# A change to a kernel

A Trainium2 kernel in Tile for eight cores. Each change is traced through the code before it is run; then its result is given, and at the end why.

## The inputs

From the reference program:

~~~python
kernel_name = 'mk_prb_d1_jaxref_r4_728603'
~~~

The reference program's inputs, by name, type and shape, before any split over the cores:

~~~text
L0_attn_x: bfloat16 [16, 1024, 256]
L0_attn_log_A: bfloat16 [256, 32]
L0_attn_B_w: bfloat16 [32, 256]
L0_attn_B_b: bfloat16 [32]
L0_attn_C_w: bfloat16 [32, 256]
L0_attn_C_b: bfloat16 [32]
L0_attn_D_skip: bfloat16 [256]
L0_attn_dt_w: bfloat16 [256, 256]
L0_attn_dt_b: bfloat16 [256]
L0_ffn_wg: bfloat16 [256, 8]
L0_ffn_w1: bfloat16 [8, 256, 1024]
L0_ffn_b1: bfloat16 [8, 1024]
L0_ffn_w2: bfloat16 [8, 1024, 256]
L0_ffn_b2: bfloat16 [8, 256]
~~~

## The kernel

This version passes the check below. Lines that stand in the diff are not repeated here, as marked.

~~~python
import numpy as np
import concourse.bass as bass
import concourse.tile as tile
from concourse import mybir
from concourse.kernels.custom_comms.mesh import tile_mesh_allgather_device
BF = mybir.dt.bfloat16
F32 = mybir.dt.float32
I32 = mybir.dt.int32
U32 = mybir.dt.uint32
ACTF = mybir.ActivationFunctionType
OP = mybir.AluOpType
AX = mybir.AxisListType
NCORE = 8
S = 1024
D = 256
NST = 32
E = 8
H = 1024
NT = 16
CAP = 4096
NSLOT_T = 39
NG = 4
GN = NST // NG
def input_shard_spec():
    return {"L0_attn_x": (("core_a", "core_b", "hbm"), None, None)}
def kernel(tc: tile.TileContext, ins: dict, outs: list) -> None:
    nc = tc.nc
    x = ins["L0_attn_x"]
    out = outs[0]
    groups = [list(range(NCORE))]
    eye = np.eye(128, dtype=np.float32)
    ident_d = nc.inline_tensor(eye, name="c_ident")
    upper_d = nc.inline_tensor(np.triu(np.ones((128, 128), np.float32), 1), name="c_upper")
    sel_d = nc.inline_tensor(
        np.kron(np.eye(8, dtype=np.float32), np.ones((1, 128), np.float32)), name="c_sel"
    )
    iota8_d = nc.inline_tensor(np.arange(8, dtype=np.float32)[None, :], name="c_iota8")
    iotaj_d = nc.inline_tensor(
        np.repeat(np.arange(40, dtype=np.float32), 8)[None, :], name="c_iotaj"
    )
    before_d = nc.inline_tensor(np.tril(np.ones((8, 8), np.float32), -1), name="c_before")
    from contextlib import ExitStack
    with ExitStack() as stk:
        cst = stk.enter_context(tc.tile_pool(name="cst", bufs=1))
        big = stk.enter_context(tc.tile_pool(name="big", bufs=1))
        tmp = stk.enter_context(tc.tile_pool(name="tmp", bufs=2))
        rep = stk.enter_context(tc.tile_pool(name="rep", bufs=GN + 4))
        lop = stk.enter_context(tc.tile_pool(name="lop", bufs=3))
        ysp = stk.enter_context(tc.tile_pool(name="ysp", bufs=2 * NG + 2))
        ffp = stk.enter_context(tc.tile_pool(name="ffp", bufs=2))
        dr = stk.enter_context(tc.tile_pool(name="dr", bufs=1, space=bass.MemoryType.DRAM))
        psU = stk.enter_context(tc.psum_pool(name="psU", bufs=2))
        psY = stk.enter_context(tc.psum_pool(name="psY", bufs=1))
        psM = stk.enter_context(tc.psum_pool(name="psM", bufs=2))
        def mtile(shape, dt=F32):
            return psM.tile(shape, dt, name="m", tag="m")
        nc.scalar.preload_act_table_set("natural_log_exp_and_others")
        x_sb = big.tile([128, NT, D], BF, name="x_sb")
        for s in range(2):
            for q in range(2):
                eng = nc.sync if q == 0 else nc.scalar
                lo = s * 8 + q * 4
                eng.dma_start(
                    out=x_sb[:, lo : lo + 4, :],
                    in_=x[s, q * 512 : (q + 1) * 512, :].rearrange("(i p) d -> p i d", p=128),
                )
        ident = cst.tile([128, 128], BF, name="ident")
# ... lines 68 to 75 stand in the diff
        nc.sync.dma_start(out=iotaj[:], in_=iotaj_d[0:1, :].rearrange("o (j e) -> o j e", e=8))
        pid = nc.sync.partition_id()
        before = cst.tile([128, 8], F32, name="before")
        nc.sync.dma_start(
            out=before[:],
            in_=before_d[bass.ds(pid, 1), :].partition_broadcast(128).rearrange("p o e -> p (o e)"),
        )
        ones = cst.tile([128, 128], BF, name="ones")
        nc.vector.memset(ones[:], 1.0)
        dtw = tmp.tile([128, 2, D], BF, name="dtw", bufs=1)
        nc.scalar.dma_start(out=dtw[:], in_=ins["L0_attn_dt_w"][:, :].rearrange("(k p) d -> p k d", p=128))
        bcw = tmp.tile([64, D], BF, name="bcw", bufs=1)
        nc.scalar.dma_start(out=bcw[0:32, :], in_=ins["L0_attn_B_w"][:, :])
        nc.scalar.dma_start(out=bcw[32:64, :], in_=ins["L0_attn_C_w"][:, :])
        wg = cst.tile([128, 2, E], BF, name="wg")
        nc.sync.dma_start(out=wg[:], in_=ins["L0_ffn_wg"][:, :].rearrange("(k p) e -> p k e", p=128))
        dtb = cst.tile([128, 2], BF, name="dtb")
        nc.sync.dma_start(out=dtb[:], in_=ins["L0_attn_dt_b"][:].rearrange("(k p) -> p k", p=128))
        dsk = cst.tile([128, 2], BF, name="dsk")
        nc.sync.dma_start(out=dsk[:], in_=ins["L0_attn_D_skip"][:].rearrange("(k p) -> p k", p=128))
        cb = cst.tile([32, 1], BF, name="cb")
        nc.sync.dma_start(out=cb[:], in_=ins["L0_attn_C_b"][:].rearrange("(p o) -> p o", o=1))
        bb = cst.tile([128, NST], BF, name="bb")
        nc.sync.dma_start(
            out=bb[:],
            in_=ins["L0_attn_B_b"][:].rearrange("(o n) -> o n", o=1).partition_broadcast(128).rearrange("p o n -> p (o n)"),
        )
        logA = tmp.tile([128, 2, NST], BF, name="logA", bufs=1)
        nc.sync.dma_start(out=logA[:], in_=ins["L0_attn_log_A"][:, :].rearrange("(k p) n -> p k n", p=128))
        negA = cst.tile([128, 2, NST], F32, name="negA")
        nc.scalar.activation(negA[:], logA[:], ACTF.Exp)
        nc.vector.tensor_scalar(negA[:], negA[:], -1.0, None, OP.mult)
        dtb_f = cst.tile([128, 2], F32, name="dtb_f")
        nc.vector.tensor_copy(dtb_f[:], dtb[:])
        cb_f = cst.tile([32, 1], F32, name="cb_f")
        nc.vector.tensor_copy(cb_f[:], cb[:])
        eps = cst.tile([128, 1], F32, name="eps")
        nc.vector.memset(eps[:], 1e-5)
        wT = cst.tile([128, 2, D], BF, name="wT")
        bcT = cst.tile([128, 2, 64], BF, name="bcT")
        pt = mtile([128, 2, D], BF)
        for k in range(2):
            for m in range(2):
                nc.tensor.transpose(pt[:, k, m * 128 : (m + 1) * 128], dtw[:, m, k * 128 : (k + 1) * 128], ident[:])
        nc.scalar.copy(wT[:], pt[:])
        pt = mtile([128, 2, 64], BF)
        for k in range(2):
            nc.tensor.transpose(pt[:, k, :], bcw[:, k * 128 : (k + 1) * 128], ident[0:64, 0:64])
        nc.scalar.copy(bcT[:], pt[:])
        diagD = cst.tile([128, 2, 128], BF, name="diagD")
        dsk_f = cst.tile([128, 2], F32, name="dsk_f")
        nc.vector.tensor_copy(dsk_f[:], dsk[:])
        for k in range(2):
            nc.vector.tensor_scalar(diagD[:, k, :], ident[:], dsk_f[:, k : k + 1], None, OP.mult)
        mv = cst.tile([128, NT, 2], F32, name="mv")
# ... lines 131 to 223 stand in the diff
                out=dg[:],
                in_=b_sb[:, s * 8 : (s + 1) * 8, n : n + 1].to_broadcast([128, 8, 128]),
                pattern=[[0, 8], [1, 128]],
                compare_op=OP.is_equal,
                fill=0.0,
# ... lines 229 to 239 stand in the diff
                    lhsT=wTok[:, s * 8 + j, hf * 128 : (hf + 1) * 128],
                    rhs=dg[:, j, :],
# ... lines 242 to 277 stand in the diff
                    nc.tensor.matmul(
                        pl[:, j, :], lhsT=xT[:, k, j * 128 : (j + 1) * 128], rhs=wg[:, k, :], start=k == 0, stop=k == 1
# ... lines 280 to 319 stand in the diff
                nx = tmp.tile([128, NT, 2 * E], F32, name="cum%d" % (lv % 2), bufs=1)
# ... lines 321 to 428 stand in the diff
            nc.scalar.copy(o[:], p[:])
# ... lines 430 to 493 stand in the diff
~~~

## The check

Each version is built for the chip and then run in the instruction-level simulator with its race detector on. The run must end, and the outputs must be finite and agree with the reference within bounds. A version can fail by a data race, a semaphore race, a deadlock, NaN or inf, wrong values, a read of memory that it has not written, or a refusal by the build. The simulator fills memory that was never written with NaN and refuses most reads of bytes that still belong to an earlier tile. Tile gives a tile its slot at its first write; tiles of one tag take their slots in the order in which the code first writes them, while other ready work may be reordered; a deadlock over slots is found when the kernel is built.

## Change 1, to the kernel above

~~~diff
--- before.py
+++ after.py
@@ -68,8 +68,9 @@
         nc.gpsimd.dma_start(out=ident[:], in_=ident_d[:, :])
         upper = cst.tile([128, 128], BF, name="upper")
         nc.gpsimd.dma_start(out=upper[:], in_=upper_d[:, :])
-        sel = cst.tile([8, 1024], BF, name="sel")
-        nc.gpsimd.dma_start(out=sel[:], in_=sel_d[:, :])
+        sel = cst.tile([128, 1024], BF, name="sel")
+        nc.vector.memset(sel[:], 0.0)
+        nc.gpsimd.dma_start(out=sel[0:8, :], in_=sel_d[:, :])
         iota8 = cst.tile([128, 8], F32, name="iota8")
         nc.sync.dma_start(out=iota8[:], in_=iota8_d[0:1, :].partition_broadcast(128).rearrange("p o e -> p (o e)"))
         iotaj = cst.tile([1, 40, 8], F32, name="iotaj")
@@ -131,93 +132,97 @@
         rstd = cst.tile([128, NT], F32, name="rstd")
         xn = big.tile([128, NT, D], BF, name="xn")
         xnT = big.tile([128, 2, NT * 128], BF, name="xnT")
-        def layer_norm(s):
-            for i in range(s * 8, s * 8 + 8):
+        def stats(lo, hi):
+            for i in range(lo, hi):
                 st = tmp.tile([128, nc.vector.BN_STATS_DIM], F32, name="bnst", bufs=4)
                 nc.vector.bn_stats(st[:], x_sb[:, i, :])
                 nc.vector.bn_aggr(mv[:, i, :], st[:])
-            sl = slice(s * 8, s * 8 + 8)
             lv = tmp.tile([128, 8], F32, name="lv")
-            nc.scalar.activation(lv[:], mv[:, sl, 1], ACTF.Ln, bias=eps[:])
-            nc.scalar.activation(rstd[:, sl], lv[:], ACTF.Exp, scale=-0.5)
-            for i in range(s * 8, s * 8 + 8):
+            nc.scalar.activation(lv[:, 0 : hi - lo], mv[:, lo:hi, 1], ACTF.Ln, bias=eps[:])
+            nc.scalar.activation(rstd[:, lo:hi], lv[:, 0 : hi - lo], ACTF.Exp, scale=-0.5)
+        def normalise(lo, hi):
+            for i in range(lo, hi):
                 nc.vector.tensor_scalar(
                     xn[:, i, :], x_sb[:, i, :], mv[:, i, 0:1], rstd[:, i : i + 1], OP.subtract, OP.mult
                 )
-            for k in range(2):
-                p = mtile([128, 1024], BF)
-                for j in range(8):
+        def flip(dst, src, lo):
+            p = mtile([128, 2, 512], BF)
+            for k in range(2):
+                for j in range(4):
                     nc.tensor.transpose(
-                        p[:, j * 128 : (j + 1) * 128], xn[:, s * 8 + j, k * 128 : (k + 1) * 128], ident[:]
+                        p[:, k, j * 128 : (j + 1) * 128], src[:, lo + j, k * 128 : (k + 1) * 128], ident[:]
                     )
-                nc.scalar.copy(xnT[:, k, s * 1024 : (s + 1) * 1024], p[:])
+            nc.scalar.copy(dst[:, :, lo * 128 : (lo + 4) * 128], p[:])
         dt = big.tile([128, 2, NT * 128], F32, name="dt")
         wTok = big.tile([128, NT, D], BF, name="wTok")
         b_sb = big.tile([128, NT, NST], BF, name="b_sb")
-        c_dram = dr.tile([2, NST, S], BF, name="c_dram")
-        def project(s):
-            cols = slice(s * 1024, (s + 1) * 1024)
-            for hf in range(2):
-                z = psU.tile([128, 1024], F32, name="z", tag="u")
-                for nb in range(2):
-                    for k in range(2):
-                        nc.tensor.matmul(
-                            z[:, nb * 512 : (nb + 1) * 512],
-                            lhsT=wT[:, k, hf * 128 : (hf + 1) * 128],
-                            rhs=xnT[:, k, s * 1024 + nb * 512 : s * 1024 + (nb + 1) * 512],
-                            start=k == 0,
-                            stop=k == 1,
-                        )
-                a = lop.tile([128, 1024], F32, name="sp_a", tag="abar")
-                nc.scalar.activation(a[:], z[:], ACTF.Abs, bias=dtb_f[:, hf : hf + 1])
-                nc.scalar.activation(a[:], a[:], ACTF.Exp, scale=-1.0)
-                nc.scalar.activation(a[:], a[:], ACTF.Ln, bias=1.0)
-                r = lop.tile([128, 1024], F32, name="sp_r", tag="abar")
+        c_dram = [dr.tile([NST, S], BF, name="c_dram%d" % s) for s in range(2)]
+        def proj_bc(s):
+            pb = mtile([128, 8, NST])
+            for j in range(8):
+                for k in range(2):
+                    nc.tensor.matmul(
+                        pb[:, j, :],
+                        lhsT=xnT[:, k, s * 1024 + j * 128 : s * 1024 + (j + 1) * 128],
+                        rhs=bcT[:, k, 0:32],
+                        start=k == 0,
+                        stop=k == 1,
+                    )
+            nc.vector.tensor_tensor(
+                b_sb[:, s * 8 : (s + 1) * 8, :], pb[:],
+                bb[:].unsqueeze(1).to_broadcast([128, 8, NST]), OP.add,
+            )
+            c_sb = tmp.tile([32, 1024], BF, name="c_sb", bufs=1)
+            for nb in range(2):
+                pc = mtile([32, 512])
+                for k in range(2):
+                    nc.tensor.matmul(
+                        pc[:],
+                        lhsT=bcT[:, k, 32:64],
+                        rhs=xnT[:, k, s * 1024 + nb * 512 : s * 1024 + (nb + 1) * 512],
+                        start=k == 0,
+                        stop=k == 1,
+                    )
+                nc.vector.tensor_scalar(
+                    c_sb[:, nb * 512 : (nb + 1) * 512], pc[:], cb_f[:, 0:1], None, OP.add
+                )
+            nc.sync.dma_start(out=c_dram[s][:, :], in_=c_sb[:])
+        def proj_dt(s, hf, nb):
+            c0 = s * 1024 + nb * 512
+            cols = slice(c0, c0 + 512)
+            z = mtile([128, 512])
+            for k in range(2):
+                nc.tensor.matmul(
+                    z[:], lhsT=wT[:, k, hf * 128 : (hf + 1) * 128], rhs=xnT[:, k, cols], start=k == 0, stop=k == 1
+                )
+            a = tmp.tile([128, 512], F32, name="sp_a")
+            r = tmp.tile([128, 512], F32, name="sp_r")
+            nc.scalar.activation(a[:], z[:], ACTF.Abs, bias=dtb_f[:, hf : hf + 1])
+            if s == 0:
                 nc.vector.tensor_scalar(r[:], z[:], dtb_f[:, hf : hf + 1], 0.0, OP.add, OP.max)
-                eng = nc.vector if s == 0 else nc.gpsimd
-                eng.tensor_tensor(dt[:, hf, cols], r[:], a[:], OP.add)
-                w = lop.tile([128, 1024], BF, name="w", tag="h")
-                eng.tensor_tensor(w[:], dt[:, hf, cols], xnT[:, hf, cols], OP.mult)
-                p = mtile([128, 8, 128], BF)
-                for j in range(8):
-                    nc.tensor.transpose(p[:, j, :], w[:, j * 128 : (j + 1) * 128], ident[:])
-                nc.scalar.copy(wTok[:, s * 8 : (s + 1) * 8, hf * 128 : (hf + 1) * 128], p[:])
-                if hf == 0:
-                    pb = mtile([128, 8, NST])
-                    for j in range(8):
-                        for k in range(2):
-                            nc.tensor.matmul(
-                                pb[:, j, :],
-                                lhsT=xnT[:, k, s * 1024 + j * 128 : s * 1024 + (j + 1) * 128],
-                                rhs=bcT[:, k, 0:32],
-                                start=k == 0,
-                                stop=k == 1,
-                            )
-                    nc.vector.tensor_tensor(
-                        b_sb[:, s * 8 : (s + 1) * 8, :], pb[:],
-                        bb[:].unsqueeze(1).to_broadcast([128, 8, NST]), OP.add,
-                    )
-                    c_sb = tmp.tile([32, 1024], BF, name="c_sb")
-                    for nb in range(2):
-                        pc = mtile([32, 512])
-                        for k in range(2):
-                            nc.tensor.matmul(
-                                pc[:],
-                                lhsT=bcT[:, k, 32:64],
-                                rhs=xnT[:, k, s * 1024 + nb * 512 : s * 1024 + (nb + 1) * 512],
-                                start=k == 0,
-                                stop=k == 1,
-                            )
-                        nc.vector.tensor_scalar(
-                            c_sb[:, nb * 512 : (nb + 1) * 512], pc[:], cb_f[:, 0:1], None, OP.add
-                        )
-                    nc.sync.dma_start(out=c_dram[s, :, :], in_=c_sb[:])
+            else:
+                nc.scalar.activation(r[:], z[:], ACTF.Relu, bias=dtb_f[:, hf : hf + 1])
+            nc.scalar.activation(a[:], a[:], ACTF.Exp, scale=-1.0)
+            nc.scalar.activation(a[:], a[:], ACTF.Ln, bias=1.0)
+            eng = nc.vector if s == 0 else nc.gpsimd
+            eng.tensor_tensor(dt[:, hf, cols], r[:], a[:], OP.add)
+            w = tmp.tile([128, 512], BF, name="w")
+            eng.tensor_tensor(w[:], dt[:, hf, cols], xnT[:, hf, cols], OP.mult)
+            return w
+        def proj_w(s, hf, nb, w):
+            p = mtile([128, 4, 128], BF)
+            for j in range(4):
+                nc.tensor.transpose(p[:, j, :], w[:, j * 128 : (j + 1) * 128], ident[:])
+            lo = s * 8 + nb * 4
+            nc.scalar.copy(wTok[:, lo : lo + 4, hf * 128 : (hf + 1) * 128], p[:])
         y_parts = {}
+        reps = {}
+        cost = {"P": 0.0, "D": 0.0}
         def rep_tiles(s, n):
             cr = rep.tile([128, 1024], BF, name="cr")
             nc.sync.dma_start(
                 out=cr[:],
-                in_=c_dram[s, n : n + 1, :].partition_broadcast(128).rearrange("p o t -> p (o t)"),
+                in_=c_dram[s][n : n + 1, :].partition_broadcast(128).rearrange("p o t -> p (o t)"),
             )
             dg = rep.tile([128, 8, 128], BF, name="dg")
             nc.gpsimd.affine_select(
@@ -229,11 +234,23 @@
                 base=0,
                 channel_multiplier=-1,
             )
-            return cr, dg
-        def unit(s, hf, n, cr, dg, y, first, last, on_dve):
-            ab = lop.tile([128, 1024], F32, name="ab", tag="abar")
-            nc.scalar.activation(ab[:], dt[:, hf, s * 1024 : (s + 1) * 1024], ACTF.Exp, scale=negA[:, hf, n : n + 1])
+            cost["P"] += 1.05
+            reps[s, n] = cr, dg
+        units = [
+            (s, g, hf, g * GN + q)
+            for s in range(2) for g in range(NG) for hf in range(2) for q in range(GN)
+        ]
+        NU = len(units)
+        ab, uu, hh, hcs, ys_ps = {}, {}, {}, {}, {}
+        def emit_a(i):
+            s, g, hf, n = units[i]
+            t = lop.tile([128, 1024], F32, name="ab", tag="abar", bufs=4)
+            nc.scalar.activation(t[:], dt[:, hf, s * 1024 : (s + 1) * 1024], ACTF.Exp, scale=negA[:, hf, n : n + 1])
+            ab[i] = t
+        def emit_u(i):
+            s, g, hf, n = units[i]
             u = psU.tile([128, 1024], F32, name="u", tag="u")
+            dg = reps[s, n][1]
             for j in range(8):
                 nc.tensor.matmul(
                     u[:, j * 128 : (j + 1) * 128],
@@ -242,36 +259,54 @@
                     start=True,
                     stop=True,
                 )
-            h = lop.tile([128, 1024], BF, name="h", tag="h")
-            nc.vector.tensor_tensor_scan(h[:], ab[:], u[:], 0.0, OP.mult, OP.add)
-            hc = lop.tile([128, 1024], BF, name="hc", tag="hc")
-            (nc.vector if on_dve else nc.gpsimd).tensor_tensor(hc[:], h[:], cr[:], OP.mult)
+            uu[i] = u
+        def emit_s(i):
+            h = lop.tile([128, 1024], BF, name="h", tag="h", bufs=4)
+            nc.vector.tensor_tensor_scan(h[:], ab.pop(i)[:], uu.pop(i)[:], 0.0, OP.mult, OP.add)
+            hh[i] = h
+            cost["D"] += 2.19
+        def emit_h(i, eng):
+            s, g, hf, n = units[i]
+            hc = lop.tile([128, 1024], BF, name="hc", tag="hc", bufs=4)
+            eng.tensor_tensor(hc[:], hh.pop(i)[:], reps[s, n][0][:], OP.mult)
+            hcs[i] = hc
+        def emit_n(i):
+            s, g, hf, n = units[i]
+            q = n - g * GN
+            if q == 0:
+                ys_ps[0] = [psY.tile([128, 512], F32, name="y%d" % nb) for nb in range(2)]
+            hc = hcs.pop(i)
             for nb in range(2):
                 nc.tensor.matmul(
-                    y[:, nb * 512 : (nb + 1) * 512], lhsT=ident[:], rhs=hc[:, nb * 512 : (nb + 1) * 512],
-                    start=first, stop=last,
-                )
+                    ys_ps[0][nb][:], lhsT=ident[:], rhs=hc[:, nb * 512 : (nb + 1) * 512],
+                    start=q == 0, stop=q == GN - 1,
+                )
+            if q == GN - 1:
+                ys = ysp.tile([128, 1024], BF, name="ys")
+                for nb in range(2):
+                    nc.scalar.copy(ys[:, nb * 512 : (nb + 1) * 512], ys_ps[0][nb][:])
+                y_parts[s, hf, g] = ys
         gate = cst.tile([128, NT, 2], F32, name="gate")
         slot = cst.tile([128, NT, 2], I32, name="slot")
         te = cst.tile([1, 40], I32, name="te")
         xd = dr.tile([40 * 128, D], BF, name="xd")
         od = dr.tile([40 * 128, D], BF, name="od")
-        def router():
+        R = {}
+        sh = [128, NT, E]
+        sh4 = [128, NT, 2, E]
+        def r_tile(name, shape, dt_=F32):
+            R[name] = tmp.tile(shape, dt_, name="r_" + name, bufs=1)
+            return R[name]
+        def router_0():
             zero = ffp.tile([128, 1024], BF, name="zero", tag="hT")
-            nc.vector.memset(zero[:], 0.0)
+            nc.gpsimd.memset(zero[:], 0.0)
             nc.sync.dma_start(
                 out=xd[:, :].rearrange("(a p b) d -> p a (b d)", p=128, b=4),
                 in_=zero[:].unsqueeze(1).to_broadcast([128, 10, 1024]),
             )
-            xT = tmp.tile([128, 2, NT * 128], BF, name="xT", bufs=1)
-            for s in range(2):
-                for k in range(2):
-                    p = mtile([128, 1024], BF)
-                    for j in range(8):
-                        nc.tensor.transpose(
-                            p[:, j * 128 : (j + 1) * 128], x_sb[:, s * 8 + j, k * 128 : (k + 1) * 128], ident[:]
-                        )
-                    nc.scalar.copy(xT[:, k, s * 1024 : (s + 1) * 1024], p[:])
+            r_tile("xT", [128, 2, NT * 128], BF)
+        def router_1():
+            xT = R["xT"]
             pl = mtile([128, NT + 1, E])
             for j in range(NT):
                 for k in range(2):
@@ -280,40 +315,49 @@
                     )
             for k in range(2):
                 nc.tensor.matmul(pl[:, NT, :], lhsT=ones[:], rhs=wg[:, k, :], start=k == 0, stop=k == 1)
-            cs = tmp.tile([128, E], F32, name="cs")
+            cs = r_tile("cs", [128, E])
             nc.vector.tensor_copy(cs[:], pl[:, NT, :])
-            lg = tmp.tile([128, NT, E], F32, name="lg", bufs=1)
-            t1 = tmp.tile([128, NT, E], F32, name="t1", bufs=1)
-            sh = [128, NT, E]
+            lg = r_tile("lg", sh)
+            t1 = r_tile("t1", sh)
             nc.vector.tensor_tensor(
                 t1[:], mv[:, :, 0:1].to_broadcast(sh), cs[:].unsqueeze(1).to_broadcast(sh), OP.mult
             )
             nc.vector.tensor_tensor(lg[:], pl[:, 0:NT, :], t1[:], OP.subtract)
             nc.vector.tensor_tensor(lg[:], lg[:], rstd[:].unsqueeze(2).to_broadcast(sh), OP.mult)
-            mx = tmp.tile([128, NT, 8], F32, name="mx", bufs=1)
-            ix = tmp.tile([128, NT, 8], U32, name="ix", bufs=1)
-            for j in range(NT):
-                nc.vector.max(mx[:, j, :], lg[:, j, :])
-                nc.vector.max_index(ix[:, j, :], mx[:, j, :], lg[:, j, :])
-            ed = tmp.tile([128, NT], F32, name="ed", bufs=1)
+            r_tile("mx", [128, NT, 8])
+            r_tile("ix", [128, NT, 8], U32)
+            cost["D"] += 0.9
+        def router_2(lo):
+            for j in range(lo, lo + 8):
+                nc.vector.max(R["mx"][:, j, :], R["lg"][:, j, :])
+            for j in range(lo, lo + 8):
+                nc.vector.max_index(R["ix"][:, j, :], R["mx"][:, j, :], R["lg"][:, j, :])
+            cost["D"] += 1.25
+        def router_3():
+            mx, ix = R["mx"], R["ix"]
+            ed = r_tile("ed", [128, NT])
             nc.vector.tensor_tensor(ed[:], mx[:, :, 1], mx[:, :, 0], OP.subtract)
             nc.scalar.activation(ed[:], ed[:], ACTF.Exp)
-            den = tmp.tile([128, NT], F32, name="den", bufs=1)
-            nc.vector.tensor_scalar(den[:], ed[:], 1.0, None, OP.add)
-            nc.vector.reciprocal(den[:], den[:])
-            ixf = tmp.tile([128, NT, 2], F32, name="ixf", bufs=1)
+            ixf = r_tile("ixf", [128, NT, 2])
             nc.vector.tensor_copy(ixf[:], ix[:, :, 0:2])
-            mask = tmp.tile([128, NT, 2, E], BF, name="mask", bufs=1)
+            mask = r_tile("mask", sh4, BF)
             for k in range(2):
                 nc.vector.tensor_tensor(
                     mask[:, :, k, :], iota8[:].unsqueeze(1).to_broadcast(sh),
                     ixf[:, :, k : k + 1].to_broadcast(sh), OP.is_equal,
                 )
+            den = r_tile("den", [128, NT])
+            nc.vector.tensor_scalar(den[:], ed[:], 1.0, None, OP.add)
+            nc.vector.reciprocal(den[:], den[:])
             pp = mtile([128, 2, NT, 2 * E])
+            R["pp"] = pp
             mflat = mask[:].rearrange("p i k e -> p (i k e)")
             nc.tensor.matmul(pp[:, 0, :, :].rearrange("p i c -> p (i c)"), lhsT=upper[:], rhs=mflat, start=True, stop=True)
             nc.tensor.matmul(pp[:, 1, :, :].rearrange("p i c -> p (i c)"), lhsT=ones[:], rhs=mflat, start=True, stop=True)
-            tot = tmp.tile([128, NT, 2 * E], F32, name="tot", bufs=1)
+            cost["D"] += 1.0
+        def router_4():
+            pp = R["pp"]
+            tot = r_tile("tot", [128, NT, 2 * E])
             nc.vector.tensor_copy(tot[:], pp[:, 1, :, :])
             cum = tot
             for lv, stp in enumerate((1, 2, 4, 8)):
@@ -321,108 +365,128 @@
                 nc.vector.tensor_copy(nx[:, 0:stp, :], cum[:, 0:stp, :])
                 nc.vector.tensor_tensor(nx[:, stp:, :], cum[:, stp:, :], cum[:, : NT - stp, :], OP.add)
                 cum = nx
-            grand = tmp.tile([128, 2, E], F32, name="grand", bufs=1)
+            grand = r_tile("grand", [128, 2, E])
             nc.vector.tensor_copy(grand[:], cum[:, NT - 1, :].rearrange("p (k e) -> p k e", k=2))
-            pre = tmp.tile([128, NT, 2, E], F32, name="pre", bufs=1)
+            pre = r_tile("pre", sh4)
             pref = pre[:].rearrange("p i k e -> p i (k e)")
             nc.vector.tensor_tensor(pref, cum[:], tot[:], OP.subtract)
             nc.vector.tensor_tensor(pref, pp[:, 0, :, :], pref, OP.add)
-            every = tmp.tile([128, 8, 2 * E], F32, name="every", bufs=1)
+            every = r_tile("every", [128, 8, 2 * E])
             tile_mesh_allgather_device(
                 tc, every[:], grand[:].rearrange("p k e -> p (k e)"), "R p f -> S p R f", replica_groups=groups
             )
-            ne = tmp.tile([128, E], F32, name="ne", bufs=1)
+            cost["D"] += 2.3
+        def router_5():
+            grand, pre, mask = R["grand"], R["pre"], R["mask"]
+            ne = r_tile("ne", [128, E])
             nc.vector.tensor_tensor(ne[:], grand[:, 0, :], grand[:, 1, :], OP.add)
             nc.vector.tensor_scalar(ne[:], ne[:], 127.0, None, OP.add)
-            nti = tmp.tile([128, E], I32, name="nti", bufs=1)
+            nti = r_tile("nti", [128, E], I32)
             nc.vector.tensor_copy(nti[:], ne[:])
             nc.vector.tensor_single_scalar(nti[:], nti[:], 7, OP.arith_shift_right)
-            ntf = tmp.tile([128, E], F32, name="ntf", bufs=1)
+            ntf = r_tile("ntf", [128, E])
             nc.vector.tensor_copy(ntf[:], nti[:])
-            one8 = tmp.tile([128, E], F32, name="one8", bufs=1)
+            one8 = r_tile("one8", [128, E])
             nc.vector.memset(one8[:], 1.0)
-            inc = tmp.tile([128, E], F32, name="inc", bufs=1)
+            inc = r_tile("inc", [128, E])
             nc.vector.tensor_tensor_scan(inc[:], one8[:], ntf[:], 0.0, OP.mult, OP.add)
-            off = tmp.tile([128, 2, E], F32, name="off", bufs=1)
+            off = r_tile("off", [128, 2, E])
             nc.vector.tensor_tensor(off[:, 0, :], inc[:], ntf[:], OP.subtract)
             nc.vector.tensor_scalar(off[:, 0, :], off[:, 0, :], 128.0, None, OP.mult)
             nc.vector.tensor_tensor(off[:, 1, :], off[:, 0, :], grand[:, 0, :], OP.add)
-            sh4 = [128, NT, 2, E]
-            t2 = tmp.tile([128, NT, 2, E], F32, name="t2", bufs=1)
+            t2 = r_tile("t2", sh4)
             nc.vector.tensor_tensor(t2[:], pre[:], off[:].unsqueeze(1).to_broadcast(sh4), OP.add)
             nc.vector.tensor_tensor(t2[:], t2[:], mask[:], OP.mult)
-            slf = tmp.tile([128, NT, 2], F32, name="slf", bufs=1)
+            slf = r_tile("slf", [128, NT, 2])
             nc.vector.tensor_reduce(slf[:], t2[:], axis=AX.X, op=OP.add)
             nc.vector.tensor_copy(slot[:], slf[:])
-            tge = tmp.tile([1, 40, 8], F32, name="tge", bufs=1)
+            tge = r_tile("tge", [1, 40, 8])
             nc.vector.tensor_tensor(tge[:], iotaj[:], inc[0:1, :].unsqueeze(1).to_broadcast([1, 40, 8]), OP.is_ge)
-            tef = tmp.tile([1, 40], F32, name="tef", bufs=1)
+            tef = r_tile("tef", [1, 40])
             nc.vector.tensor_reduce(tef[:], tge[:], axis=AX.X, op=OP.add)
             nc.vector.tensor_scalar(tef[:], tef[:], 7.0, None, OP.min)
             nc.vector.tensor_copy(te[:], tef[:])
-            for j in range(NT):
-                for k in range(2):
-                    nc.gpsimd.indirect_dma_start(
-                        out=xd[:, :],
-                        out_offset=bass.IndirectOffsetOnAxis(ap=slot[:, j, k : k + 1].bitcast(U32), axis=0),
-                        in_=xn[:, j, :],
-                        in_offset=None,
-                    )
-            tv = tmp.tile([128, 8, 2 * E], F32, name="tv", bufs=1)
+            cost["D"] += 3.0
+        def scatter(j):
+            for k in range(2):
+                nc.gpsimd.indirect_dma_start(
+                    out=xd[:, :],
+                    out_offset=bass.IndirectOffsetOnAxis(ap=slot[:, j, k : k + 1].bitcast(U32), axis=0),
+                    in_=xn[:, j, :],
+                    in_offset=None,
+                )
+            cost["P"] += 1.95
+        def router_6():
+            every, pre, mask, ed, den = (R[k] for k in ("every", "pre", "mask", "ed", "den"))
+            tv = r_tile("tv", [128, 8, 2 * E])
             nc.vector.tensor_tensor(tv[:], every[:], before[:].unsqueeze(2).to_broadcast([128, 8, 2 * E]), OP.mult)
-            gp = tmp.tile([128, 2, E], F32, name="gp", bufs=1)
+            gp = r_tile("gp", [128, 2, E])
             nc.vector.tensor_reduce(
                 gp[:].rearrange("p k e -> p (k e)"), tv[:].rearrange("p r c -> p c r"), axis=AX.X, op=OP.add
             )
-            all0 = tmp.tile([128, E], F32, name="all0", bufs=1)
+            all0 = r_tile("all0", [128, E])
             nc.vector.tensor_reduce(all0[:], every[:, :, 0:E].rearrange("p r e -> p e r"), axis=AX.X, op=OP.add)
             nc.vector.tensor_tensor(gp[:, 1, :], gp[:, 1, :], all0[:], OP.add)
             nc.vector.tensor_tensor(pre[:], pre[:], gp[:].unsqueeze(1).to_broadcast(sh4), OP.add)
             nc.vector.tensor_tensor(pre[:], pre[:], mask[:], OP.mult)
-            loc = tmp.tile([128, NT, 2], F32, name="loc", bufs=1)
+            loc = r_tile("loc", [128, NT, 2])
             nc.vector.tensor_reduce(loc[:], pre[:], axis=AX.X, op=OP.add)
             nc.vector.tensor_scalar(loc[:], loc[:], float(CAP), None, OP.is_lt)
             nc.vector.tensor_tensor(gate[:, :, 0], den[:], loc[:, :, 0], OP.mult)
             nc.vector.tensor_tensor(ed[:], ed[:], den[:], OP.mult)
             nc.vector.tensor_tensor(gate[:, :, 1], ed[:], loc[:, :, 1], OP.mult)
+            cost["D"] += 1.8
         w1, b1, w2, b2 = (ins["L0_ffn_" + k] for k in ("w1", "b1", "w2", "b2"))
-        def ffn_tile(j):
+        bias_t = [cst.tile([128, 128 + D], BF, name="bias%d" % k) for k in range(2)]
+        for t in bias_t:
+            nc.vector.memset(t[:], 0.0)
+        row0 = cst.tile([128, 128], BF, name="row0")
+        nc.vector.memset(row0[:], 0.0)
+        nc.vector.memset(row0[0:1, :], 1.0)
+        F = {}
+        def ffn_load(j):
             ev = nc.sync.value_load(te[0:1, j : j + 1], min_val=0, max_val=7)
             w1s = ffp.tile([128, 2, H], BF, name="w1s")
             nc.sync.dma_start(out=w1s[:], in_=w1[bass.ds(ev, 1), :, :].rearrange("o (k p) h -> p (o k) h", p=128))
             w2s = ffp.tile([128, 8, D], BF, name="w2s")
             nc.sync.dma_start(out=w2s[:], in_=w2[bass.ds(ev, 1), :, :].rearrange("o (k p) d -> p (o k) d", p=128))
-            b1s = ffp.tile([8, 128], BF, name="b1s")
-            nc.sync.dma_start(out=b1s[:], in_=b1[bass.ds(ev, 1), :].rearrange("o (k p) -> (o k) p", p=128))
-            b2s = ffp.tile([1, D], BF, name="b2s")
-            nc.sync.dma_start(out=b2s[:], in_=b2[bass.ds(ev, 1), :])
+            bs = bias_t[j % 2]
+            nc.sync.dma_start(out=bs[0:8, 0:128], in_=b1[bass.ds(ev, 1), :].rearrange("o (k p) -> (o k) p", p=128))
+            nc.sync.dma_start(out=bs[0:1, 128:], in_=b2[bass.ds(ev, 1), :])
             xg = ffp.tile([128, D], BF, name="xg")
             nc.sync.dma_start(out=xg[:], in_=xd[j * 128 : (j + 1) * 128, :])
+            F[j] = [w1s, w2s, bs, xg]
+        def ffn_flip(j):
+            xg = F[j][3]
             p = mtile([128, 2, 128], BF)
             for k in range(2):
                 nc.tensor.transpose(p[:, k, :], xg[:, k * 128 : (k + 1) * 128], ident[:])
             xgT = ffp.tile([128, 2, 128], BF, name="xgT")
             nc.scalar.copy(xgT[:], p[:])
             hT = ffp.tile([128, 8, 128], BF, name="hT")
-            for q in range(2):
-                p = mtile([128, 4, 128])
-                nc.tensor.matmul(
-                    p[:].rearrange("p a b -> p (a b)"), lhsT=b1s[:], rhs=sel[:, q * 512 : (q + 1) * 512],
-                    start=True, stop=False, skip_group_check=True,
-                )
-                for c in range(4):
-                    for k in range(2):
-                        nc.tensor.matmul(
-                            p[:, c, :],
-                            lhsT=w1s[:, k, (q * 4 + c) * 128 : (q * 4 + c + 1) * 128],
-                            rhs=xgT[:, k, :],
-                            start=False,
-                            stop=k == 1 and c == 3,
-                            skip_group_check=True,
-                        )
-                nc.scalar.activation(hT[:, q * 4 : (q + 1) * 4, :], p[:], ACTF.Relu)
+            F[j] += [xgT, hT]
+        def ffn_up(j, q):
+            w1s, w2s, bs, xg, xgT, hT = F[j]
+            p = mtile([128, 4, 128])
+            nc.tensor.matmul(
+                p[:].rearrange("p a b -> p (a b)"), lhsT=bs[:, 0:128], rhs=sel[:, q * 512 : (q + 1) * 512],
+                start=True, stop=False, skip_group_check=True,
+            )
+            for c in range(4):
+                for k in range(2):
+                    nc.tensor.matmul(
+                        p[:, c, :],
+                        lhsT=w1s[:, k, (q * 4 + c) * 128 : (q * 4 + c + 1) * 128],
+                        rhs=xgT[:, k, :],
+                        start=False,
+                        stop=k == 1 and c == 3,
+                        skip_group_check=True,
+                    )
+            nc.scalar.activation(hT[:, q * 4 : (q + 1) * 4, :], p[:], ACTF.Relu)
+        def ffn_down(j):
+            w1s, w2s, bs, xg, xgT, hT = F.pop(j)
             p = mtile([128, D])
-            nc.tensor.matmul(p[:], lhsT=ones[0:1, :], rhs=b2s[:], start=True, stop=False)
+            nc.tensor.matmul(p[:], lhsT=row0[:], rhs=bs[:, 128:], start=True, stop=False)
             for c in range(8):
                 nc.tensor.matmul(p[:], lhsT=hT[:, c, :], rhs=w2s[:, c, :], start=False, stop=c == 7)
             o = ffp.tile([128, D], BF, name="o_sb")
@@ -430,64 +494,172 @@
             nc.sync.dma_start(out=od[j * 128 : (j + 1) * 128, :], in_=o[:])
         mine = [dr.tile([S, D], BF, name="mine%d" % s) for s in range(2)]
         every_out = [dr.tile([NCORE, S, D], BF, name="every_out%d" % s) for s in range(2)]
-        def finish(s):
-            of = ffp.tile([128, 8, D], BF, name="of", bufs=1)
-            for j in range(8):
-                i = s * 8 + j
-                p = mtile([128, D])
-                nc.tensor.matmul(p[:], lhsT=ident[:], rhs=x_sb[:, i, :], start=True, stop=False, skip_group_check=True)
-                for hf in range(2):
+        of = [big.tile([128, 8, D], BF, name="of%d" % s) for s in range(2)]
+        base = big.tile([128, 8, D], BF, name="base")
+        gath = {}
+        def gather(i):
+            for k in range(2):
+                go = ffp.tile([128, D], BF, name="go", bufs=6)
+                nc.gpsimd.indirect_dma_start(
+                    out=go[:],
+                    out_offset=None,
+                    in_=od[:, :],
+                    in_offset=bass.IndirectOffsetOnAxis(ap=slot[:, i, k : k + 1].bitcast(U32), axis=0),
+                )
+                dgt = ffp.tile([128, 128], BF, name="dgt", bufs=6)
+                nc.scalar.activation(dgt[:], ident[:], ACTF.Copy, scale=gate[:, i, k : k + 1])
+                gath[i, k] = go, dgt
+            cost["P"] += 1.95
+        def total(i, gs, dst):
+            s, j = divmod(i, 8)
+            p = mtile([128, D])
+            nc.tensor.matmul(p[:], lhsT=ident[:], rhs=x_sb[:, i, :], start=True, stop=False, skip_group_check=True)
+            for hf in range(2):
+                nc.tensor.matmul(
+                    p[:, hf * 128 : (hf + 1) * 128], lhsT=xnT[:, hf, i * 128 : (i + 1) * 128], rhs=diagD[:, hf, :],
+                    start=False, stop=False, skip_group_check=True,
+                )
+            for hf in range(2):
+                for g in gs:
                     nc.tensor.matmul(
-                        p[:, hf * 128 : (hf + 1) * 128], lhsT=xnT[:, hf, i * 128 : (i + 1) * 128], rhs=diagD[:, hf, :],
+                        p[:, hf * 128 : (hf + 1) * 128],
+                        lhsT=y_parts[s, hf, g][:, j * 128 : (j + 1) * 128],
+                        rhs=ident[:],
                         start=False, stop=False, skip_group_check=True,
                     )
-                for k in range(2):
-                    go = ffp.tile([128, D], BF, name="go", bufs=4)
-                    nc.gpsimd.indirect_dma_start(
-                        out=go[:],
-                        out_offset=None,
-                        in_=od[:, :],
-                        in_offset=bass.IndirectOffsetOnAxis(ap=slot[:, i, k : k + 1].bitcast(U32), axis=0),
-                    )
-                    dgt = ffp.tile([128, 128], BF, name="dgt", bufs=4)
-                    nc.scalar.activation(dgt[:], ident[:], ACTF.Copy, scale=gate[:, i, k : k + 1])
-                    nc.tensor.matmul(p[:], lhsT=dgt[:], rhs=go[:], start=False, stop=False, skip_group_check=True)
-                for hf in range(2):
-                    for g in range(NG):
-                        nc.tensor.matmul(
-                            p[:, hf * 128 : (hf + 1) * 128],
-                            lhsT=y_parts[s, hf, g][:, j * 128 : (j + 1) * 128],
-                            rhs=ident[:],
-                            start=False, stop=hf == 1 and g == NG - 1, skip_group_check=True,
-                        )
-                nc.scalar.copy(of[:, j, :], p[:])
-            nc.sync.dma_start(out=mine[s][:, :].rearrange("(j p) d -> p j d", p=128), in_=of[:])
+            for k in range(2):
+                go, dgt = gath.pop((i, k))
+                nc.tensor.matmul(p[:], lhsT=dgt[:], rhs=go[:], start=False, stop=k == 1, skip_group_check=True)
+            nc.scalar.copy(dst, p[:])
+        def total_last(j, g):
+            p = mtile([128, D])
+            nc.tensor.matmul(p[:], lhsT=ident[:], rhs=base[:, j, :], start=True, stop=False, skip_group_check=True)
+            for hf in range(2):
+                nc.tensor.matmul(
+                    p[:, hf * 128 : (hf + 1) * 128],
+                    lhsT=y_parts[1, hf, g][:, j * 128 : (j + 1) * 128],
+                    rhs=ident[:],
+                    start=False, stop=hf == 1, skip_group_check=True,
+                )
+            nc.scalar.copy(of[1][:, j, :], p[:])
+        def send(s):
+            nc.sync.dma_start(out=mine[s][:, :].rearrange("(j p) d -> p j d", p=128), in_=of[s][:])
             tile_mesh_allgather_device(tc, every_out[s][:, :, :], mine[s][:, :], replica_groups=groups)
             nc.sync.dma_start(
                 out=out[:, :, :].rearrange("(r s) t d -> s r t d", s=2)[s],
                 in_=every_out[s][:, :, :],
             )
-        layer_norm(0)
-        project(0)
-        layer_norm(1)
-        project(1)
-        work = [router] + [lambda j=j: ffn_tile(j) for j in range(NSLOT_T)]
-        done0 = False
-        count = 0
-        for s in range(2):
-            for g in range(NG):
-                reps = {n: rep_tiles(s, n) for n in range(g * GN, (g + 1) * GN)}
-                for hf in range(2):
-                    y = psY.tile([128, 1024], F32, name="y")
-                    for q, n in enumerate(range(g * GN, (g + 1) * GN)):
-                        unit(s, hf, n, *reps[n], y, q == 0, q == GN - 1, count % 5 == 4)
-                        count += 1
-                        if count >= 4 and count % 2 == 0 and work:
-                            work.pop(0)()
-                        elif not work and s == 1 and not done0:
-                            done0 = True
-                            finish(0)
-                    ys = ysp.tile([128, 1024], BF, name="ys")
-                    nc.scalar.copy(ys[:], y[:])
-                    y_parts[s, hf, g] = ys
-        finish(1)
+        ET = mybir.EngineType
+        todo = {}
+        def at(i, fn, *args):
+            todo.setdefault(i, []).append((fn, args))
+        F0 = 24
+        for lo in (8, 12):
+            at(1 if lo == 8 else 2, flip, xnT, xn, lo)
+        at(0, router_0)
+        for q in range(4):
+            at(1 + q, lambda q=q: flip(R["xT"], x_sb, q * 4))
+        at(5, router_1)
+        at(6, router_2, 0)
+        at(7, router_2, 8)
+        at(8, router_3)
+        at(9, router_4)
+        at(11, router_5)
+        for j in range(NT):
+            at(12 + j // 2, scatter, j)
+        at(14, router_6)
+        ws = {}
+        steps = 20
+        for hf in range(2):
+            for nb in range(2):
+                def dt1(hf=hf, nb=nb):
+                    ws[hf, nb] = proj_dt(1, hf, nb)
+                    cost["P"] += 2.5
+                at(steps, dt1)
+                at(steps + 2, lambda hf=hf, nb=nb: proj_w(1, hf, nb, ws.pop((hf, nb))))
+                steps += 4
+        at(40, proj_bc, 1)
+        for j in range(NSLOT_T):
+            f = F0 + 2 * j
+            at(f - 2, ffn_load, j)
+            at(f - 1, ffn_flip, j)
+            at(f, ffn_up, j, 0)
+            at(f, ffn_up, j, 1)
+            at(f + 1, ffn_down, j)
+        G0 = F0 + 2 * NSLOT_T + 2
+        for j in range(NT):
+            at(G0 + j, gather, j)
+            if j < 8:
+                at(G0 + j + 2, lambda j=j: total(j, range(NG), of[0][:, j, :]))
+            else:
+                at(G0 + j + 2, lambda j=j: total(j, range(NG - 1), base[:, j - 8, :]))
+        at(G0 + 10, send, 0)
+        with tc.manual_schedule(engines={ET.PE, ET.Activation, ET.DVE, ET.Pool}):
+            stats(0, 4)
+            stats(4, 8)
+            normalise(0, 4)
+            flip(xnT, xn, 0)
+            normalise(4, 8)
+            flip(xnT, xn, 4)
+            w00 = proj_dt(0, 0, 0)
+            w01 = proj_dt(0, 0, 1)
+            proj_bc(0)
+            proj_w(0, 0, 0, w00)
+            proj_w(0, 0, 1, w01)
+            rep_tiles(0, 0)
+            rep_tiles(0, 1)
+            emit_a(0)
+            emit_a(1)
+            emit_u(0)
+            emit_u(1)
+            stats(8, 16)
+            emit_a(2)
+            w10 = proj_dt(0, 1, 0)
+            w11 = proj_dt(0, 1, 1)
+            proj_w(0, 1, 0, w10)
+            proj_w(0, 1, 1, w11)
+            for n in range(2, GN):
+                rep_tiles(0, n)
+            cost["P"] = cost["D"] = 0.0
+            late = []
+            lag = []
+            for i in range(NU):
+                s, g, hf, n = units[i]
+                emit_s(i)
+                for fn in late:
+                    fn()
+                late = []
+                if cost["P"] + 2.08 <= cost["D"] + 1.0:
+                    emit_h(i, nc.gpsimd)
+                    cost["P"] += 2.08
+                else:
+                    late.append(lambda i=i: emit_h(i, nc.vector))
+                    cost["D"] += 0.61
+                if i == 1:
+                    normalise(8, 16)
+                if i + 3 < NU:
+                    emit_a(i + 3)
+                if i >= 2:
+                    emit_n(i - 2)
+                if i + 2 < NU:
+                    emit_u(i + 2)
+                q = i % (2 * GN)
+                nxt = i // (2 * GN) + 1
+                if nxt < 2 * NG:
+                    s2, g2 = divmod(nxt, NG)
+                    if 4 <= q < 8:
+                        rep_tiles(s2, g2 * GN + q - 4)
+                    elif 10 <= q < 14:
+                        rep_tiles(s2, g2 * GN + q - 6)
+                for fn, args in todo.pop(i, []):
+                    fn(*args)
+            for fn in late:
+                fn()
+            emit_n(NU - 2)
+            emit_n(NU - 1)
+            for i in sorted(todo):
+                for fn, args in todo[i]:
+                    fn(*args)
+            for j in range(8):
+                total_last(j, NG - 1)
+            send(1)
~~~

### Trace

1. The hunks in order:
- `sel`: [8, 1024] becomes [128, 1024], zeroed, with rows 0 to 7 loaded.
- Prologue: `layer_norm`/`project` split into `stats`, `normalise`, `flip`, `proj_bc`, `proj_dt`, `proj_w`. New tmp tags `sp_a`, `sp_r`, `w`. `c_sb` goes to bufs=1. `c_dram` becomes two tiles.
- Units: `unit` split into `emit_a`, `emit_u`, `emit_s`, `emit_h`, `emit_n`. lop tags `abar`, `h`, `hc` go to bufs=4. psY becomes two one-bank tiles.
- Router: cut into `router_0` to `router_6` and `scatter`, with tiles kept in `R`.
- FFN: `bias_t`, `row0`, and five `ffn_*` pieces.
- Finish: `of` moves into `big`, and `base` is new there; `go` and `dgt` go to bufs=6; `gather`, `total`, `total_last`, `send` are new.
- Driver: `todo` lists run under `tc.manual_schedule` for PE, Activation, DVE, Pool.

2. `sel`. `lhsT=bs[:, 0:128]` and `rhs=sel[...]` now contract over 128 rows. Could rows 8 to 127 be NaN? `nc.vector.memset(sel[:], 0.0)` and `nc.vector.memset(t[:], 0.0)` write every row first. Row 0 of columns 128 onward takes b2, and `row0` is 1 only on partition 0, so `row0.T @ bs[:, 128:]` is b2 on every token. Closed.

3. PSUM. psU: 2 × 4096 B = 4 banks. psY: y0 and y1, one bank each, bufs=1 = 2. psM: largest tile is [128, 2, 512] BF = 2048 B, two slots = 2. Total 8 of 8. Each output of `proj_dt` is 512 fp32, one bank. Closed.

4. Accumulation in `emit_n`. y0 and y1 now sit in separate banks, with start at q == 0 and stop at q == 7, so neither clears the other's bits. `total` starts once over all 256 columns, then accumulates. Closed.

5. Pipeline. Before the loop: `emit_a(0..2)`, `emit_u(0..1)`. Trip 0: `emit_s(0)`, `emit_a(3)`, `emit_u(2)`. Four abar slots and two u slots suffice because the scan of i precedes their reuse. A late `emit_h(i)` runs in trip i+1 after `emit_s(i+1)`, and `emit_n(i)` comes in trip i+2, so `hcs[i]` exists. Closed.

6. Replicas. GN = 32 // 4 = 8, so units number 2·4·2·8 = 128. In group 0, q=4..7 makes the next group's n=0..3 and q=10..13 makes n=4..7. Twelve `cr`/`dg` slots hold eight current plus four next. The fifth next tile, at q=10, needs the current tile n=0: its last `dg` use is `emit_u` at q=6 and its last `cr` use is `emit_h` for q=8, emitted by trip 9. Closed.

7. `ysp`, unchanged at `bufs=2 * NG + 2` = 10. The tile for block k = i // 8 is written when unit 8k+7 reaches `emit_n`, in trip 8k+9. Block 10 is the eleventh tile, in trip 89, and needs block 0's slot. Who last reads block 0? `total(j, range(NG), ...)` for j = 0..7 reads `y_parts[0, 0, 0]`. G0 = 24 + 78 + 2 = 104, so `total(7)` is in trip 113. Is that ahead of trip 89 on any engine? No. With ACT in written order, the `ys` copy of trip 89 waits for a PE read in trip 113. That read needs `dgt`, an ACT instruction of trip 111, behind the waiting copy. That is a cycle if the manual schedule holds the written order. The passing code called `finish(0)` around count 83, before that slot was needed.

8. SBUF space. Several tags grew: does the sum still fit? Bytes per partition:
- big: x_sb, xn, xnT, wTok 4 × 8192; dt 16384; b_sb 1024; of 2 × 4096; base 4096 = 62464.
- rep: 12 × (2048 + 2048) = 49152.
- lop: abar 4 × 4096, h 4 × 2048, hc 4 × 2048 = 32768.
- ysp: 10 × 2048 = 20480.
- ffp: hT 4096, w1s 8192, w2s 8192, xg 1024, xgT 1024, o_sb 1024, go 3072, dgt 1536 = 28160.

These sum to 193024.

9. tmp, the rest:
- dtw 1024, bcw 512, logA 128, bnst and lv about 160, c_sb 2048.
- sp_a 2 × 2048, sp_r 2 × 2048, w 2 × 1024 = 10240.
- xT 8192.
- Router: cs 32; lg, t1, mx, ix, mask 5 × 512; ed, den, ixf 256; tot 1024; cum0 and cum1 2048; grand 64; pre 1024; every 512; five [128, 8] tiles 160; off 64; t2 1024; slf 128; tge 1280; tef 160; tv 512; gp, all0, loc 224 = 11072.

tmp is about 33376. cst: sel 2048, iotaj 1280, wT 1024, bias 2 × 768, diagD 512, row0 256, and small ones: about 8730.

10. Total: 193024 + 33376 + 8730 = about 235130 B. The Trainium skill's SBUF page gives 224 KiB active per partition on trn2, about 208 KiB (212992 B) usable after the descriptor scratch. The total is over by about 22100 B, and exceeds even the full 229376 B.

11. Is the method sound against the passing version? There: big 50176, rep 49152, lop 24576, ysp 20480, ffp 32256, cst about 6940, tmp about 25220 = about 208800, under 212992. So the count agrees with code that built. Growth is about 26 KiB: `of`/`base` +12288 in big, lop +8192, the `sp_a`/`sp_r`/`w` tags +10240, biases +1792, less about 6200 back from ffp and `c_sb`. Could pools share space over time? Every pool is entered on one `ExitStack` and stays open to the end, and each tag owns its slots. Pools `rep` and `ysp` did not shrink. The suspicion holds.

12. Remaining places. Router tiles in `R` are written before use: `ed` and `den` in `router_3`, `every` and `pre` in `router_4`, read in `router_6`. `slot` is written at trip 11, scatter starts at 12 and ends at 19, and the first `ffn_load` is at trip 22. `proj_dt(1, ...)` at trips 20 to 32 precedes `emit_a(64)` in trip 61. Relu with bias on ACT equals the earlier add and max. These close.

13. Weighing. Two faults are met while building. The space overflow follows from tile shapes and bufs alone, whatever the schedule, and needs no assumption on instruction order. The `ysp` cycle needs the slots to have been laid out and the written order to be held. The forecast is that the build refuses the kernel for lack of SBUF; the slot deadlock over `ys` is the second candidate.

Verdict before the run: the build refuses it (chance of passing: 3 in 100).

### Result

The version was refused by the build.

~~~text
ValueError: Not enough space for pool "ffp" with 27.5 kb per partition, max_allocated=0 in MemoryType.SB. There was 5.5 kb per partition left
Pool allocated at kernel.py:60
~~~

## Trying a fix

Steps 8 to 11 found this: pool "ffp" wants 27.5 kb, step 8's 28160 B, and 5.5 kb is left, so 22.0 kb must go. Long-lived tiles and spare slots can supply that. Against step 7's `ys` cycle 14 slots are taken, costing 8 kb more, also paid here.

~~~diff
--- before.py
+++ after.py
@@ -45,7 +45,7 @@
         big = stk.enter_context(tc.tile_pool(name="big", bufs=1))
         tmp = stk.enter_context(tc.tile_pool(name="tmp", bufs=2))
-        rep = stk.enter_context(tc.tile_pool(name="rep", bufs=GN + 4))
+        rep = stk.enter_context(tc.tile_pool(name="rep", bufs=GN + 2))
         lop = stk.enter_context(tc.tile_pool(name="lop", bufs=3))
-        ysp = stk.enter_context(tc.tile_pool(name="ysp", bufs=2 * NG + 2))
+        ysp = stk.enter_context(tc.tile_pool(name="ysp", bufs=4 * NG - 2))
         ffp = stk.enter_context(tc.tile_pool(name="ffp", bufs=2))
         dr = stk.enter_context(tc.tile_pool(name="dr", bufs=1, space=bass.MemoryType.DRAM))
@@ -146,5 +146,5 @@
                     xn[:, i, :], x_sb[:, i, :], mv[:, i, 0:1], rstd[:, i : i + 1], OP.subtract, OP.mult
                 )
-        def flip(dst, src, lo):
+        def flip(dst, src, lo, d0=0):
             p = mtile([128, 2, 512], BF)
             for k in range(2):
@@ -153,5 +153,5 @@
                         p[:, k, j * 128 : (j + 1) * 128], src[:, lo + j, k * 128 : (k + 1) * 128], ident[:]
                     )
-            nc.scalar.copy(dst[:, :, lo * 128 : (lo + 4) * 128], p[:])
+            nc.scalar.copy(dst[:, :, (lo - d0) * 128 : (lo - d0 + 4) * 128], p[:])
         dt = big.tile([128, 2, NT * 128], F32, name="dt")
         wTok = big.tile([128, NT, D], BF, name="wTok")
@@ -245,5 +245,5 @@
         def emit_a(i):
             s, g, hf, n = units[i]
-            t = lop.tile([128, 1024], F32, name="ab", tag="abar", bufs=4)
+            t = lop.tile([128, 1024], F32, name="ab", tag="abar", bufs=3)
             nc.scalar.activation(t[:], dt[:, hf, s * 1024 : (s + 1) * 1024], ACTF.Exp, scale=negA[:, hf, n : n + 1])
             ab[i] = t
@@ -262,5 +262,5 @@
             uu[i] = u
         def emit_s(i):
-            h = lop.tile([128, 1024], BF, name="h", tag="h", bufs=4)
+            h = lop.tile([128, 1024], BF, name="h", tag="h", bufs=3)
             nc.vector.tensor_tensor_scan(h[:], ab.pop(i)[:], uu.pop(i)[:], 0.0, OP.mult, OP.add)
             hh[i] = h
@@ -305,5 +305,5 @@
                 in_=zero[:].unsqueeze(1).to_broadcast([128, 10, 1024]),
             )
-            r_tile("xT", [128, 2, NT * 128], BF)
+            R["xT"] = [ffp.tile([128, 2, S], BF, name="xT%d" % s, tag="w1s") for s in range(2)]
         def router_1():
             xT = R["xT"]
@@ -312,5 +312,5 @@
                 for k in range(2):
                     nc.tensor.matmul(
-                        pl[:, j, :], lhsT=xT[:, k, j * 128 : (j + 1) * 128], rhs=wg[:, k, :], start=k == 0, stop=k == 1
+                        pl[:, j, :], lhsT=xT[j // 8][:, k, (j % 8) * 128 : (j % 8 + 1) * 128], rhs=wg[:, k, :], start=k == 0, stop=k == 1
                     )
             for k in range(2):
@@ -495,6 +495,4 @@
         mine = [dr.tile([S, D], BF, name="mine%d" % s) for s in range(2)]
         every_out = [dr.tile([NCORE, S, D], BF, name="every_out%d" % s) for s in range(2)]
-        of = [big.tile([128, 8, D], BF, name="of%d" % s) for s in range(2)]
-        base = big.tile([128, 8, D], BF, name="base")
         gath = {}
         def gather(i):
@@ -534,5 +532,5 @@
         def total_last(j, g):
             p = mtile([128, D])
-            nc.tensor.matmul(p[:], lhsT=ident[:], rhs=base[:, j, :], start=True, stop=False, skip_group_check=True)
+            nc.tensor.matmul(p[:], lhsT=ident[:], rhs=x_sb[:, 8 + j, :], start=True, stop=False, skip_group_check=True)
             for hf in range(2):
                 nc.tensor.matmul(
@@ -542,7 +540,9 @@
                     start=False, stop=hf == 1, skip_group_check=True,
                 )
-            nc.scalar.copy(of[1][:, j, :], p[:])
+            nc.scalar.copy(x_sb[:, 8 + j, :], p[:])
         def send(s):
-            nc.sync.dma_start(out=mine[s][:, :].rearrange("(j p) d -> p j d", p=128), in_=of[s][:])
+            nc.sync.dma_start(
+                out=mine[s][:, :].rearrange("(j p) d -> p j d", p=128), in_=x_sb[:, s * 8 : (s + 1) * 8, :]
+            )
             tile_mesh_allgather_device(tc, every_out[s][:, :, :], mine[s][:, :], replica_groups=groups)
             nc.sync.dma_start(
@@ -559,5 +559,5 @@
         at(0, router_0)
         for q in range(4):
-            at(1 + q, lambda q=q: flip(R["xT"], x_sb, q * 4))
+            at(1 + q, lambda q=q: flip(R["xT"][q // 2], x_sb, q * 4, (q // 2) * 8))
         at(5, router_1)
         at(6, router_2, 0)
@@ -591,7 +591,7 @@
             at(G0 + j, gather, j)
             if j < 8:
-                at(G0 + j + 2, lambda j=j: total(j, range(NG), of[0][:, j, :]))
+                at(G0 + j + 2, lambda j=j: total(j, range(NG), x_sb[:, j, :]))
             else:
-                at(G0 + j + 2, lambda j=j: total(j, range(NG - 1), base[:, j - 8, :]))
+                at(G0 + j + 2, lambda j=j: total(j, range(NG - 1), x_sb[:, j, :]))
         at(G0 + 10, send, 0)
         with tc.manual_schedule(engines={ET.PE, ET.Activation, ET.DVE, ET.Pool}):
@@ -648,8 +648,8 @@
                 if nxt < 2 * NG:
                     s2, g2 = divmod(nxt, NG)
-                    if 4 <= q < 8:
-                        rep_tiles(s2, g2 * GN + q - 4)
-                    elif 10 <= q < 14:
+                    if 6 <= q < 8:
                         rep_tiles(s2, g2 * GN + q - 6)
+                    elif 10 <= q < 16:
+                        rep_tiles(s2, g2 * GN + q - 8)
                 for fn, args in todo.pop(i, []):
                     fn(*args)
~~~

Writing totals into `x_sb` frees 12288 B, `xT` halves in the `w1s` slots 8192, `rep` at ten 8192, `abar` and `h` at three 6144; `ysp` at fourteen takes 8192. Net 26624 B is gained, so 31.5 kb meets 27.5 kb. Each reused slot's last reader is written earlier: block 0 of `ys` ends in trip 113, block 14 starts in trip 121. Risks are helper scratch beyond the 4 kb margin, and a hidden race or deadlock around the collectives. Chance of passing: 77 in 100.

The patched version passed the check.

The run confirms that the build now finds the space and that `x_sb` may hold the totals. The patched version was not run on a chip. The patch cures the fault. It gives up the fourth `abar` and `h` slots, two of the four replica slots beyond a group's eight, and separate buffers for the totals. Fourteen `ysp` slots match the trip count, but no run tested ten slots with this written order within a fitting layout, nor any hunk alone.

## Why change 1 failed

The rule is a capacity limit: the pools open together must fit the usable part of each partition, which the Trainium skill's SBUF page gives as about 208 KiB on trn2. One `ExitStack` holds every pool to the end, so no pool frees space for another. Before the change nothing but smaller totals protected these lines: the totals had one `of` in `ffp`, and `abar`, `h` and `hc` had three slots each.

On a chip. The build refuses this version, so no program exists and nothing reaches a chip.

The trace in hindsight. The forecast was right, and steps 8 to 11 decided it. The estimate leaves 6022 B before `ffp` where the build reports 5.5 kb; the printed lines do not explain the small difference.

One detail of step 7 is false. `total` writes its `y_parts` matmuls before those with `dgt`, so the read of block 0 in `total(7)` does not need the `dgt` of trip 111. In written order that read still stands behind the matmuls of `total(6)`, which need the `dgt` of trip 110, also behind the waiting copy. The cycle remains on step 7's assumption. Step 1's five `ffn_*` pieces are four functions, `ffn_up` being called twice per tile.

The result settles the space doubt only. Step 7's cycle was not run; it rests on `tc.manual_schedule` holding the written order. In the patched version blocks 0 to 13 of `ys` have a slot each, and block 14 comes in trip 121, after `total(7)` in trip 113, so the cycle cannot arise there.

To carry over. When a change splits tiles, raises `bufs` and adds tags in pools that all stay open together, total every pool in bytes per partition against the usable SBUF, since the pool the message names need not be the one that grew.
